# A change to a kernel

A Trainium2 kernel in Tile for eight cores. Each change is traced through the code before it is run; then its result is given, and at the end why.

## The inputs

From the reference program:

~~~python
kernel_name = 'mk_perceiver_d1_seqx_r4_9ce5fa'
~~~

The reference program's inputs, by name, type and shape, before any split over the cores:

~~~text
x: bfloat16 [2, 256, 256]
ctx_1024: bfloat16 [2, 4096, 256]
L0_xattn_Wq: bfloat16 [256, 1024]
L0_xattn_bq: bfloat16 [1024]
L0_xattn_Wk: bfloat16 [256, 1024]
L0_xattn_bk: bfloat16 [1024]
L0_xattn_Wv: bfloat16 [256, 1024]
L0_xattn_bv: bfloat16 [1024]
L0_xattn_Wo: bfloat16 [1024, 256]
L0_xattn_bo: bfloat16 [256]
L0_attn_W_q: bfloat16 [256, 256]
L0_attn_W_k: bfloat16 [256, 256]
L0_attn_W_v: bfloat16 [256, 256]
L0_attn_W_o: bfloat16 [256, 256]
L0_attn_W_down_kv: bfloat16 [256, 64]
L0_attn_W_up_k: bfloat16 [64, 256]
L0_attn_W_up_v: bfloat16 [64, 256]
L0_ffn_w_gate: bfloat16 [704, 256]
L0_ffn_w_up: bfloat16 [704, 256]
L0_ffn_w_down: bfloat16 [256, 704]
~~~

## The kernel

This version passes the check below.

~~~python
import numpy as np
import concourse.bass as bass
from concourse import mybir
BF = mybir.dt.bfloat16
F32 = mybir.dt.float32
I32 = mybir.dt.int32
ACTF = mybir.ActivationFunctionType
ALU = mybir.AluOpType
AX = mybir.AxisListType
PE = mybir.EngineType.PE
ALL8 = [list(range(8))]
B = ("core_a",)
def input_shard_spec():
    four = ("core_b", "hbm")
    eight = ("core_a", "core_b", "hbm")
    return {
        "x": ("core_a", None, None),
        "ctx_1024": ("core_a", None, None),
        "L0_xattn_Wq": (None, four),
        "L0_xattn_Wk": (None, four),
        "L0_xattn_Wv": (None, four),
        "L0_xattn_bq": (four,),
        "L0_xattn_bk": (four,),
        "L0_xattn_bv": (four,),
        "L0_ffn_w_gate": (eight, None),
        "L0_ffn_w_up": (eight, None),
        "L0_ffn_w_down": (eight, None),
    }
def kernel(tc, ins, outs):
    nc = tc.nc
    x = ins["x"][0]
    ctx = ins["ctx_1024"][0]
    out = outs[0]
    pid_sp = nc.sync.partition_id()
    own_sp = (pid_sp & 3) * 64
    pid_v = nc.vector.partition_id()
    own_v = nc.s_assert_within((pid_v & 3) * 64, 0, 192)
    grp_v = nc.s_assert_within(pid_v & 4, 0, 4)
    pid_t = nc.tensor.partition_id()
    own_t = nc.s_assert_within((pid_t & 3) * 64, 0, 192)
    grp_t = nc.s_assert_within(pid_t & 4, 0, 4)
    t = np.arange(256, dtype=np.float32)
    dec = np.exp(-0.01 * np.abs(t[:, None] - t[None, :])).astype(np.float32) / 16.0
    dec = dec.reshape(2, 128, 4, 64).transpose(2, 1, 0, 3)
    dec_d = nc.inline_tensor(np.ascontiguousarray(dec.reshape(4 * 128, 128)), name="decay_tab")
    hm = (np.arange(128)[:, None] // 16 % 2 == np.arange(2)[None, :]).astype(np.float32)
    hm_d = nc.inline_tensor(np.ascontiguousarray(hm), name="headmask_tab")
    with (
        tc.sbuf_pool(name="sb", bufs=1) as sb,
        tc.sbuf_pool(name="wk", bufs=3) as wk,
        tc.psum_pool(name="psc", bufs=2) as psc,
        tc.psum_pool(name="ppj", bufs=2) as ppj,
        tc.psum_pool(name="pav", bufs=2) as pav,
    ):
        def T(shape, dt, name):
            return sb.tile(shape, dt, name=name)
        warm = T([128, 512], BF, "warm")
        nc.vector.memset(warm[:], 0.0)
        ones = T([1, 128], BF, "ones")
        nc.vector.memset(ones[:], 1.0)
        eps = T([128, 1], F32, "eps")
        nc.vector.memset(eps[:], 1e-5)
        ident = T([128, 128], BF, "ident")
        nc.gpsimd.memset(ident[:], 1.0)
        nc.gpsimd.affine_select(out=ident[:], in_=ident[:], pattern=[[-1, 128]], compare_op=ALU.is_equal, fill=0.0, base=0, channel_multiplier=1)
        vext = T([128, 2, 32, 130], BF, "vext")
        for e in range(2):
            nc.gpsimd.memset(vext[:, :, :, 65 * e + 64 : 65 * e + 65], 1.0)
        v2 = T([128, 2, 16, 17], BF, "v2")
        nc.gpsimd.memset(v2[:, :, :, 16:17], 1.0)
        def load_kp(name, src, eng):
            tl = T([128, 2, 256], BF, name)
            eng.dma_start(out=tl[:], in_=src.rearrange("(k p) n -> p k n", p=128))
            return tl
        nc.scalar.preload_act_table_set("natural_log_exp_and_others")
        x_sb = load_kp("x_sb", x, nc.sync)
        w_k = load_kp("w_k", ins["L0_xattn_Wk"], nc.scalar)
        w_v = load_kp("w_v", ins["L0_xattn_Wv"], nc.scalar)
        wq = load_kp("wq", ins["L0_xattn_Wq"], nc.scalar)
        cxT = [T([128, 2, 512], BF, f"cxT{i}") for i in range(8)]
        for i in range(8):
            nc.sync.dma_start_transpose(cxT[i][:], ctx[512 * i : 512 * i + 512, :])
        bq = T([128, 2], BF, "bq")
        bv = T([128, 2], BF, "bv")
        with nc.allow_non_contiguous_dma(reason="small"):
            nc.gpsimd.dma_start(out=bq[:], in_=ins["L0_xattn_bq"].rearrange("(k p) -> p k", p=128))
            nc.gpsimd.dma_start(out=bv[:], in_=ins["L0_xattn_bv"].rearrange("(k p) -> p k", p=128))
        wf = T([88, 3, 256], BF, "wf")
        nc.gpsimd.dma_start(out=wf[:, 0, :], in_=ins["L0_ffn_w_gate"][:, :])
        nc.gpsimd.dma_start(out=wf[:, 1, :], in_=ins["L0_ffn_w_up"][:, :])
        nc.gpsimd.dma_start(out=wf[:, 2, :], in_=ins["L0_ffn_w_down"][:, :].flatten().rearrange("(p f) -> p f", p=88))
        ak = load_kp("ak", ins["L0_attn_W_k"], nc.sync)
        av_ = load_kp("av_", ins["L0_attn_W_v"], nc.sync)
        adn = T([128, 2, 64], BF, "adn")
        nc.sync.dma_start(out=adn[:], in_=ins["L0_attn_W_down_kv"].rearrange("(k p) n -> p k n", p=128))
        auk = T([64, 256], BF, "auk")
        nc.sync.dma_start(out=auk[:], in_=ins["L0_attn_W_up_k"][:, :])
        auv = T([64, 256], BF, "auv")
        nc.sync.dma_start(out=auv[:], in_=ins["L0_attn_W_up_v"][:, :])
        wo = T([128, 8, 256], BF, "wo")
        nc.sync.dma_start(out=wo[:], in_=ins["L0_xattn_Wo"].rearrange("(k p) n -> p k n", p=128))
        bo = T([1, 256], BF, "bo")
        nc.sync.dma_start(out=bo[:], in_=ins["L0_xattn_bo"][:].unsqueeze(0))
        x_own = T([64, 256], BF, "x_own")
        nc.sync.dma_start(out=x_own[:], in_=x[bass.ds(own_sp, 64), :])
        dect = T([128, 2, 64], F32, "dect")
        nc.sync.dma_start(out=dect[:], in_=dec_d[bass.ds(own_sp * 2, 128), :].rearrange("p (t q) -> p t q", t=2))
        hmask = T([128, 2], F32, "hmask")
        nc.sync.dma_start(out=hmask[:], in_=hm_d[:, :])
        aq = load_kp("aq", ins["L0_attn_W_q"], nc.sync)
        ao = load_kp("ao", ins["L0_attn_W_o"], nc.sync)
        def stats2(src, name):
            st = wk.tile([128, 2, 6], F32, name=name + "_st")
            mv = wk.tile([128, 2, 2], F32, name=name + "_mv")
            rs = wk.tile([128, 2], F32, name=name + "_rs")
            for i in range(2):
                nc.vector.bn_stats(out=st[:, i], in_=src(i))
                nc.vector.bn_aggr(out=mv[:, i], in_=st[:, i])
            nc.scalar.activation(rs[:], mv[:, :, 1], ACTF.Ln, bias=eps[:])
            nc.scalar.activation(rs[:], rs[:], ACTF.Exp, scale=-0.5)
            return mv, rs
        def layernorm(dst, src, n, name):
            st = wk.tile([128, 6], F32, name=name + "_st")
            mv = wk.tile([128, 2], F32, name=name + "_mv")
            rs = wk.tile([128, 1], F32, name=name + "_rs")
            nc.vector.bn_stats(out=st[:n], in_=src)
            nc.vector.bn_aggr(out=mv[:n], in_=st[:n])
            nc.scalar.activation(rs[:n], mv[:n, 1:2], ACTF.Ln, bias=eps[:n])
            nc.scalar.activation(rs[:n], rs[:n], ACTF.Exp, scale=-0.5)
            nc.vector.tensor_scalar(dst, src, mv[:n, 0:1], rs[:n, 0:1], ALU.subtract, ALU.mult)
        kT = [T([128, 32, 128], BF, f"kT{p}") for p in range(2)]
        def evac(eng, dst, src):
            if eng is nc.scalar:
                eng.copy(dst, src)
            else:
                eng.tensor_copy(dst, src)
        R = [slice(0, 64), slice(64, 128)]
        def kproj(p, i, eng=None):
            pt = ppj.tile([128, 512], F32, name="ps_k", tag="pj")
            for k in range(2):
                nc.tensor.matmul(pt[:], w_k[:, k, 128 * p : 128 * p + 128], cxT[i][:, k, :], start=(k == 0), stop=(k == 1))
            evac(eng or nc.vector, kT[p][:, 4 * i : 4 * i + 4, :].rearrange("p t k -> p (t k)"), pt[:])
        def vproj(p, i, eng=None):
            pt = ppj.tile([128, 4, 128], F32, name="ps_v", tag="pj")
            for t in range(4):
                for k in range(2):
                    nc.tensor.matmul(pt[:, t, :], cxT[i][:, k, 128 * t : 128 * t + 128], w_v[:, k, 128 * p : 128 * p + 128], start=(k == 0), stop=(k == 1))
            dst = vext[:, p, 4 * i : 4 * i + 4, :].rearrange("p s (h d) -> p s h d", h=2)[:, :, :, 0:64]
            evac(eng or nc.vector, dst, pt[:].rearrange("p t (h d) -> p t h d", h=2))
        pex = {}
        def scores(p, s):
            pt = psc.tile([128, 2, 2, 256], F32, name="ps_s", tag="sc")
            for k in range(2):
                for e in range(2):
                    nc.tensor.matmul(pt[:, e, k, :], kT[p][R[e], 2 * s + k, :], qT[R[e], p, :], start=True, stop=True)
            ex = wk.tile([128, 2, 2, 256], BF, name="ex", tag="ex", bufs=4)
            nc.scalar.activation(ex[:], pt[:], ACTF.Exp)
            pex[(p, s)] = ex
        acc = {}
        def avmm(p, s):
            if s == 0:
                acc[p] = pav.tile([128, 2, 2, 65], F32, name="acc", tag="acc")
            ex = pex.pop((p, s))
            for k in range(2):
                for e in range(2):
                    for qt in range(2):
                        nc.tensor.matmul(acc[p][:, qt, e, :], ex[:, e, k, 128 * qt : 128 * qt + 128], vext[:, p, 2 * s + k, 65 * e : 65 * e + 65],
                                         start=(s == 0 and k == 0 and e == 0 and qt == 0), stop=(s == 15 and k == 1), skip_group_check=True)
        oTm = [T([128, 256], BF, f"oTm{p}") for p in range(2)]
        onorm = {}
        def normalize(p):
            rec = wk.tile([128, 2, 2, 1], F32, name="orec")
            on = wk.tile([128, 2, 2, 64], BF, name="on")
            a = acc[p]
            nc.vector.reciprocal(rec[:], a[:, :, :, 64:65])
            nc.vector.tensor_tensor(on[:], a[:, :, :, 0:64], rec[:].broadcast_to([128, 2, 2, 64]), ALU.mult)
            onorm[p] = on
        def transpose_o(p):
            on = onorm[p]
            po = (psc if p else ppj).tile([128, 2, 128], BF, name="ps_o", tag="sc" if p else "pj")
            for qt in range(2):
                nc.tensor.transpose(po[:, qt, :], on[:, qt].rearrange("p e d -> p (e d)"), ident[:])
            nc.vector.tensor_scalar(oTm[p][:], po[:].rearrange("p t q -> p (t q)"), bvf[:, p : p + 1], None, ALU.add)
        oTe = [T([128, 8, 256], BF, f"oTe{p}") for p in range(2)]
        def exchange(p):
            with tc.collective(replica_groups=ALL8, shared_outs=[oTe[p][:]], sems=1) as cc:
                (recv,) = cc.sems
                inc = cc.remote_dma_broadcast_einops(oTe[p][:], oTm[p][:], remote_sem=recv, repeat="R p f -> S p R f")
                cc.wait_inc(recv, inc, acquire=[oTe[p][:]])
        p1 = None
        pX = None
        def own_rows(lhsT, rhs, first):
            nc.tensor.matmul(pX[0:64, :], lhsT, rhs, start=first, stop=False, skip_group_check=True)
            for h in range(2):
                nc.tensor.matmul(pX[64:128, 128 * h : 128 * h + 128], lhsT, rhs[:, 128 - 128 * h : 256 - 128 * h], start=first and h == 0, stop=False, skip_group_check=True)
        def x1_begin():
            for i in range(2):
                nc.tensor.matmul(p1[i][:], ident[:], x_sb[:, i, :], start=True, stop=False, skip_group_check=True)
                nc.tensor.matmul(p1[i][:], ones[:, :], bo[:], start=False, stop=False, skip_group_check=True)
        def x1_pair(p):
            for i in range(2):
                for c in range(4):
                    nc.tensor.matmul(p1[i][:], oTe[p][:, bass.ds(grp_t + c, 1), 128 * i : 128 * i + 128].rearrange("p a q -> p (a q)"), wo[:, 2 * c + p, :],
                                     start=False, stop=(p == 1 and c == 3), skip_group_check=True)
        def own_begin():
            own_rows(ident[:64, :64], x_own[:], True)
            own_rows(ones[:, :64], bo[:], False)
        oT_own = [T([128, 4, 64], BF, f"oT_own{p}") for p in range(2)]
        def own_slice(p):
            nc.vector.tensor_copy(oT_own[p][:], oTe[p][:, bass.ds(grp_v, 4), bass.ds(own_v, 64)])
        def own_pair(p):
            for c in range(4):
                own_rows(oT_own[p][:, c, :], wo[:, 2 * c + p, :], False)
        def fp4(dst, src, n, nb, w, eng2, name):
            am = w.tile([128, nb], F32, name=name + "_am")
            sc = w.tile([128, nb], F32, name=name + "_sc")
            iv = w.tile([128, nb], F32, name=name + "_iv")
            xq = w.tile([128, nb, 16], F32, name=name + "_x")
            m = w.tile([128, nb, 16], F32, name=name + "_m")
            nc.vector.tensor_reduce(out=am[:n], in_=src, axis=AX.X, op=ALU.max, apply_absolute_value=True)
            yield
            nc.vector.tensor_scalar(sc[:n], am[:n], 1.0 / 6.0, 1e-12, ALU.mult, ALU.max)
            nc.vector.reciprocal(iv[:n], sc[:n])
            nc.vector.tensor_scalar(iv[:n], iv[:n], 1.0 - 2.0**-22, None, ALU.mult)
            eng2.tensor_tensor(xq[:n], src, iv[:n].unsqueeze(2).broadcast_to([n, nb, 16]), ALU.mult)
            yield
            yield
            yield
            nc.vector.tensor_scalar(m[:n].bitcast(I32), xq[:n].bitcast(I32), 0x7F800000, None, ALU.bitwise_and)
            yield
            nc.vector.tensor_scalar(m[:n], m[:n], 1.0, 1.5 * 2.0**22, ALU.max, ALU.mult)
            eng2.tensor_tensor(xq[:n], xq[:n], m[:n], ALU.add)
            eng2.tensor_tensor(xq[:n], xq[:n], m[:n], ALU.subtract)
            eng2.tensor_tensor(dst, xq[:n], sc[:n].unsqueeze(2).broadcast_to([n, nb, 16]), ALU.mult)
            yield
        wfq = T([88, 3, 256], BF, "wfq")
        dn_d = nc.dram_tensor("dn_scratch", [88, 256], BF, kind="Internal")
        wdq = T([32, 704], BF, "wdq")
        wTm = T([128, 544], BF, "wTm")
        nc.gpsimd.memset(wTm[:], 0.0)
        wTe = T([128, 8, 544], BF, "wTe")
        CH = [(0, 128), (128, 128), (352, 128), (480, 128), (256, 96), (608, 96)]
        def quant_weights():
            yield from fp4(wfq[:].rearrange("p a (b s) -> p (a b) s", s=16), wf[:].rearrange("p a (b s) -> p (a b) s", s=16), 88, 48, sb, nc.gpsimd, "wq4")
            nc.sync.dma_start(out=dn_d[:, :], in_=wfq[:, 2, :])
            nc.sync.dma_start(out=wdq[:], in_=dn_d[:, :].flatten().rearrange("(p f) -> p f", p=32))
        def ffn_weights():
            pt = ppj.tile([128, 544], BF, name="ps_w", tag="pj")
            for a in range(2):
                for k in range(2):
                    c0 = (2 * a + k) * 88
                    nc.tensor.transpose(pt[:, c0 : c0 + 88], wfq[:, a, 128 * k : 128 * k + 128], ident[:88, :88])
            for n, (i0, sz) in enumerate(CH):
                nc.tensor.transpose(pt[:sz, 352 + 32 * n : 384 + 32 * n], wdq[:, i0 : i0 + sz], ident[:32, :32])
            nc.vector.tensor_copy(wTm[:, 0:480], pt[:, 0:480])
            nc.vector.tensor_copy(wTm[0:96, 480:544], pt[0:96, 480:544])
            with tc.collective(replica_groups=ALL8, shared_outs=[wTe[:]], sems=1) as cc:
                (recv,) = cc.sems
                inc = cc.remote_dma_broadcast_einops(wTe[:], wTm[:], remote_sem=recv, repeat="R p f -> S p R f")
                cc.wait_inc(recv, inc, acquire=[wTe[:]])
        kk = T([128, 2, 256], BF, "kk")
        vv = T([128, 2, 256], BF, "vv")
        sT = T([128, 2, 256], BF, "sT")
        aT = T([64, 256], BF, "aT")
        lw = [None]
        def latent1_mm():
            lw[0] = psc.tile([128, 2, 512], F32, name="ps_l", tag="sc")
            pt = lw[0][:, 0].rearrange("p (j n) -> p j n", j=2)
            for j in range(2):
                for i in range(2):
                    nc.tensor.matmul(pt[:, j, 128 * i : 128 * i + 128], ak[:, i, 128 * j : 128 * j + 128], ident[:], start=True, stop=False, skip_group_check=True)
                    nc.tensor.matmul(pt[:, j, 128 * i : 128 * i + 128], av_[:, i, 128 * j : 128 * j + 128], ident[:], start=False, stop=True, skip_group_check=True)
        def latent1_ev():
            nc.scalar.copy(sT[:].rearrange("p j n -> p (j n)"), lw[0][:, 0])
        def latent2():
            pt2 = lw[0][0:64, 1, 0:256]
            for j in range(2):
                nc.tensor.matmul(pt2, adn[:, j, :], sT[:, j, :], start=(j == 0), stop=(j == 1))
            nc.scalar.copy(aT[:], pt2)
        def latent3():
            pt3 = psc.tile([128, 2, 512], F32, name="ps_l3", tag="sc")
            for n, (dst, up) in enumerate(((kk, auk), (vv, auv))):
                for i in range(2):
                    nc.tensor.matmul(pt3[:, n, 256 * i : 256 * i + 256], aT[:, 128 * i : 128 * i + 128], up[:], start=True, stop=True)
                evac(nc.scalar if n else nc.vector, dst[:].rearrange("p j n -> p (j n)"), pt3[:, n])
        def keep_warm(n):
            wp = psc.tile([128, 512], F32, name="ps_warm", tag="sc")
            for _ in range(n):
                nc.tensor.matmul(wp[:], warm[:, 0:128], warm[:], start=True, stop=True)
        xn = T([128, 2, 256], BF, "xn")
        xnT = T([128, 2, 256], BF, "xnT")
        bq8 = T([128, 2], F32, "bq8")
        bvf = T([128, 2], F32, "bvf")
        qT = T([128, 2, 256], BF, "qT")
        units = [(f, p, i) for p in range(2) for i in range(8) for f in (kproj, vproj)]
        def unit(n, eng=None):
            if n < 32:
                f, p, i = units[n]
                f(p, i, eng)
        with tc.manual_schedule(engines={PE, mybir.EngineType.Pool, mybir.EngineType.DVE, mybir.EngineType.Activation}):
            wps = psc.tile([128, 512], F32, name="ps_warm", tag="sc")
            for _ in range(8):
                nc.tensor.matmul(wps[:], warm[:, 0:128], warm[:], start=True, stop=True)
            mv, rs = stats2(lambda i: x_sb[:, i, :], "ln1")
            for i in range(2):
                nc.vector.tensor_scalar(xn[:, i, :], x_sb[:, i, :], mv[:, i, 0:1], rs[:, i : i + 1], ALU.subtract, ALU.mult)
            unit(0, nc.scalar)
            unit(1, nc.scalar)
            ps = psc.tile([128, 2, 256], BF, name="ps_xt", tag="sc")
            for i in range(2):
                for k in range(2):
                    nc.tensor.transpose(ps[:, k, 128 * i : 128 * i + 128], xn[:, i, 128 * k : 128 * k + 128], ident[:])
            nc.vector.tensor_copy(xnT[:], ps[:])
            nc.vector.tensor_scalar(bq8[:], bq[:], 0.125, None, ALU.mult)
            unit(2, nc.scalar)
            psq = psc.tile([128, 2, 256], F32, name="ps_q", tag="sc")
            for p in range(2):
                for k in range(2):
                    nc.tensor.matmul(psq[:, p, :], wq[:, k, 128 * p : 128 * p + 128], xnT[:, k, :], start=(k == 0), stop=(k == 1))
            nc.scalar.activation(qT[:, 0, :], psq[:, 0, :], ACTF.Identity, bias=bq8[:, 0:1], scale=0.125)
            nc.vector.tensor_scalar(qT[:, 1, :], psq[:, 1, :], 0.125, bq8[:, 1:2], ALU.mult, ALU.add)
            unit(3)
            unit(4)
            nc.vector.tensor_copy(bvf[:], bv[:])
            bg = quant_weights()
            for b in range(16):
                for n in (2 * b, 2 * b + 1):
                    scores(*divmod(n, 16))
                for n in (2 * b - 2, 2 * b - 1):
                    if n >= 0:
                        avmm(*divmod(n, 16))
                if b == 8:
                    normalize(0)
                unit(2 * b + 5)
                unit(2 * b + 6)
                if b == 9:
                    transpose_o(0)
                    exchange(0)
                if b >= 1:
                    next(bg, None)
                    next(bg, None)
                if b == 11:
                    ffn_weights()
                if b == 13:
                    own_slice(0)
                if b == 14:
                    p1 = [ppj.tile([128, 256], F32, name=f"ps_x1{i}", tag="pj") for i in range(2)]
                    x1_begin()
                if b == 15:
                    x1_pair(0)
            avmm(1, 14)
            avmm(1, 15)
            normalize(1)
            latent1_mm()
            latent1_ev()
            pX = pav.tile([128, 256], F32, name="ps_own", tag="acc")
            own_begin()
            transpose_o(1)
            exchange(1)
            latent2()
            own_pair(0)
            latent3()
            own_slice(1)
            x1_pair(1)
            mv, rs = stats2(lambda i: p1[i][:], "ln2")
            own_pair(1)
            xn1 = T([128, 2, 256], BF, "xn1")
            xn1T = T([128, 2, 256], BF, "xn1T")
            nmr = wk.tile([128, 1], F32, name="nmr")
            nc.vector.tensor_scalar(nmr[:], mv[:, 1, 0:1], rs[:, 1:2], -1.0, ALU.mult, ALU.mult)
            nc.vector.tensor_scalar(xn1[:, 0, :], p1[0][:], mv[:, 0, 0:1], rs[:, 0:1], ALU.subtract, ALU.mult)
            nc.scalar.activation(xn1[:, 1, :], p1[1][:], ACTF.Identity, bias=nmr[:], scale=rs[:, 1:2])
            pst = psc.tile([128, 2, 1024], BF, name="ps_xt1", tag="sc")
            for i in range(2):
                for k in range(2):
                    nc.tensor.transpose(pst[:, k, 128 * i : 128 * i + 128], xn1[:, i, 128 * k : 128 * k + 128], ident[:])
            nc.vector.tensor_copy(xn1T[:, 0], pst[:, 0, 0:256])
            nc.scalar.copy(xn1T[:, 1], pst[:, 1, 0:256])
            pq = pav.tile([128, 2, 64], F32, name="ps_q2", tag="acc")
            for m in range(2):
                for k in range(2):
                    nc.tensor.matmul(pq[:, m, :], aq[:, k, 128 * m : 128 * m + 128], xn1T[:, k, bass.ds(own_t, 64)], start=(k == 0), stop=(k == 1))
            qb = T([128, 2, 2, 64], BF, "qb")
            nc.vector.tensor_tensor(qb[:], pq[:].unsqueeze(2).broadcast_to([128, 2, 2, 64]), hmask[:].unsqueeze(1).unsqueeze(3).broadcast_to([128, 2, 2, 64]), ALU.mult)
            krT = T([128, 2, 256], BF, "krT")
            pk = [ppj.tile([128, 256], F32, name=f"ps_kr{m}", tag="pj") for m in range(2)]
            for m in range(2):
                for k in range(2):
                    nc.tensor.matmul(pk[m][:], kk[:, k, 128 * m : 128 * m + 128], xn1T[:, k, :], start=(k == 0), stop=(k == 1))
            nc.scalar.copy(krT[:, 0], pk[0][:])
            nc.vector.tensor_copy(krT[:, 1], pk[1][:])
            pv = ppj.tile([128, 2, 256], F32, name="ps_vr", tag="pj")
            for kt in range(2):
                for k in range(2):
                    nc.tensor.matmul(pv[:, kt, :], xn1T[:, k, 128 * kt : 128 * kt + 128], vv[:, k, :], start=(k == 0), stop=(k == 1))
            nc.scalar.copy(v2[:, :, :, 0:16], pv[:].rearrange("p t (h d) -> p t h d", h=16))
            ss = [psc.tile([128, 2, 2, 256], F32, name="ps_sa", tag="sc"), psc.tile([128, 2, 2, 256], F32, name="ps_sb", tag="sc")]
            for kt in range(2):
                for m in range(2):
                    for r in range(4):
                        rr = slice(32 * r, 32 * r + 32)
                        nc.tensor.matmul(ss[r // 2][:, r % 2, kt, 128 * m : 128 * m + 128], krT[rr, m, 128 * kt : 128 * kt + 128], qb[rr, m].rearrange("p a q -> p (a q)"), start=True, stop=True)
            e2 = T([128, 2, 2, 2, 2, 2, 64], BF, "e2")
            po2 = ppj.tile([128, 8, 17], F32, name="ps_o2", tag="pj")
            for g in range(2):
                for kt in range(2):
                    sd = wk.tile([128, 2, 4, 64], F32, name="sd", tag="sd", bufs=4)
                    nc.vector.tensor_tensor(sd[:], ss[g][:, :, kt, :].rearrange("p r (a q) -> p r a q", a=4), dect[:, kt, :].unsqueeze(1).unsqueeze(1).broadcast_to([128, 2, 4, 64]), ALU.mult)
                    nc.scalar.activation(e2[:, g, kt].rearrange("p r m a q -> p r (m a) q"), sd[:], ACTF.Exp)
                    for j in range(4):
                        for m in range(2):
                            pr = 4 * g + j
                            nc.tensor.matmul(po2[64 * m : 64 * m + 64, pr, :], e2[:, g, kt, j // 2, m, j % 2, :], v2[:, kt, 8 * m + pr, :],
                                             start=(g == 0 and kt == 0 and j == 0), stop=(kt == 1), skip_group_check=True)
            flag = T([1, 1], I32, "flag")
            nc.vector.memset(flag[:], 0)
            o2n = T([128, 8, 16], BF, "o2n")
            rc2 = T([128, 8, 1], F32, "rc2")
            nc.vector.reciprocal(rc2[:], po2[:, :, 16:17])
            nc.vector.tensor_tensor(o2n[:], po2[:, :, 0:16], rc2[:].broadcast_to([128, 8, 16]), ALU.mult)
            pt2 = ppj.tile([128, 128], BF, name="ps_t2", tag="pj")
            nc.tensor.transpose(pt2[:], o2n[:].rearrange("p a d -> p (a d)"), ident[:])
            o2T = T([128, 128], BF, "o2T")
            nc.vector.tensor_copy(o2T[:], pt2[:])
            for m in range(2):
                own_rows(o2T[:, 64 * m : 64 * m + 64], ao[:, m, :], False)
            DL = 2.0**-21
            KR = 1.5 * 2.0**22
            def round_fp4(dst, y, rs_, bsc, nb, name):
                iv = wk.tile([128, nb], F32, name=name + "_iv")
                sc = wk.tile([128, nb], F32, name=name + "_sc")
                n = wk.tile([128, nb, 16], F32, name=name + "_n")
                c = wk.tile([128, nb, 16], F32, name=name + "_c")
                bc = [128, nb, 16]
                nc.vector.reciprocal(iv[:], bsc)
                if rs_ is None:
                    nc.vector.tensor_tensor(n[:], y, iv[:].unsqueeze(2).broadcast_to(bc), ALU.mult)
                else:
                    nc.vector.scalar_tensor_tensor(n[:], y, rs_, iv[:].unsqueeze(2).broadcast_to(bc), ALU.mult, ALU.mult)
                nc.vector.tensor_scalar(sc[:], bsc, 1.0 - DL, None, ALU.mult)
                nc.vector.tensor_scalar(c[:].bitcast(I32), n[:].bitcast(I32), 0x7F800000, None, ALU.bitwise_and)
                nc.vector.tensor_scalar(c[:], c[:], 1.0, KR, ALU.max, ALU.mult)
                nc.vector.tensor_tensor(n[:], n[:], c[:], ALU.add)
                nc.vector.tensor_tensor(n[:], n[:], c[:], ALU.subtract)
                nc.vector.tensor_tensor(dst, n[:], sc[:].unsqueeze(2).broadcast_to(bc), ALU.mult)
            st3 = wk.tile([128, 6], F32, name="st3")
            mv3 = wk.tile([128, 2], F32, name="mv3")
            rs3 = wk.tile([128, 1], F32, name="rs3")
            rc3 = wk.tile([128, 1], F32, name="rc3")
            y3 = wk.tile([128, 8, 16], F32, name="y3")
            am3 = wk.tile([128, 8], F32, name="am3")
            b3 = wk.tile([128, 8], F32, name="b3")
            nc.vector.bn_stats(out=st3[:], in_=pX[:])
            nc.vector.bn_aggr(out=mv3[:], in_=st3[:])
            nc.scalar.activation(rs3[:], mv3[:, 1:2], ACTF.Ln, bias=eps[:])
            nc.scalar.activation(rs3[:], rs3[:], ACTF.Exp, scale=-0.5)
            nc.scalar.activation(rc3[:], rs3[:], ACTF.Copy, scale=1.0 / (6.0 * (1.0 - DL)))
            nc.scalar.preload_act_table_set("silu_and_others")
            nc.vector.tensor_scalar(y3[:], pX[:, 0:128].rearrange("p (b s) -> p b s", s=16), mv3[:, 0:1], None, ALU.subtract)
            nc.vector.tensor_reduce(out=am3[:], in_=y3[:], axis=AX.X, op=ALU.max, apply_absolute_value=True)
            nc.vector.tensor_scalar(b3[:], am3[:], rc3[:, 0:1], 1e-12 / (1.0 - DL), ALU.mult, ALU.max)
            xq = T([128, 8, 16], BF, "xq")
            round_fp4(xq[:], y3[:], rs3[:, 0:1], b3[:], 8, "xq4")
            ptx = ppj.tile([128, 128], BF, name="ps_xq", tag="pj")
            nc.tensor.transpose(ptx[:], xq[:].rearrange("p b s -> p (b s)"), ident[:])
            xqT = T([128, 2, 64], BF, "xqT")
            nc.vector.tensor_copy(xqT[:].rearrange("p h r -> p (h r)"), ptx[:])
            pg = psc.tile([128, 2, 512], F32, name="ps_gu", tag="sc")
            for a in range(2):
                for k in range(2):
                    for h in range(2):
                        nc.tensor.matmul(pg[64 * h : 64 * h + 64, a, 0:352].rearrange("p (r i) -> p r i", r=4), xqT[:, k, :],
                                         wTe[:, 4 * h : 4 * h + 4, (2 * a + k) * 88 : (2 * a + k) * 88 + 88],
                                         start=(k == 0), stop=(k == 1), skip_group_check=True)
            sg = T([128, 352], F32, "sg")
            nc.scalar.activation(sg[:], pg[:, 0, 0:352], ACTF.Silu)
            hh = T([128, 22, 16], F32, "hh")
            nc.vector.tensor_tensor(hh[:].rearrange("p b s -> p (b s)"), pg[:, 1, 0:352], sg[:], ALU.mult)
            amh = wk.tile([128, 22], F32, name="amh")
            bh = wk.tile([128, 22], F32, name="bh")
            nc.vector.tensor_reduce(out=amh[:], in_=hh[:], axis=AX.X, op=ALU.max, apply_absolute_value=True)
            nc.vector.tensor_scalar(bh[:], amh[:], 1.0 / (6.0 * (1.0 - DL)), 1e-12 / (1.0 - DL), ALU.mult, ALU.max)
            hq = T([128, 22, 16], BF, "hq")
            round_fp4(hq[:], hh[:], None, bh[:], 22, "hq4")
            hqf = hq[:].rearrange("p b s -> p (b s)")
            pth = [ppj.tile([128, 2, 128], BF, name="ps_h0", tag="pj"), ppj.tile([128, 2, 128], BF, name="ps_h1", tag="pj")]
            for c in range(3):
                sz = 128 if c < 2 else 96
                nc.tensor.transpose(pth[c // 2][:sz, c % 2, :], hqf[:, 128 * c : 128 * c + sz], ident[:])
            hT = T([128, 3, 128], BF, "hT")
            nc.vector.tensor_copy(hT[:, 0:2], pth[0][:])
            nc.scalar.copy(hT[:96, 2], pth[1][:96, 0])
            order = [(0, 0, 0, 128), (1, 0, 1, 128), (2, 1, 0, 128), (3, 1, 1, 128), (4, 0, 2, 96), (5, 1, 2, 96)]
            for n, (ch, half, c, sz) in enumerate(order):
                for h in range(2):
                    nc.tensor.matmul(pX[64 * h : 64 * h + 64, 0:128].rearrange("p (r o) -> p r o", r=4), hT[:sz, c, 64 * half : 64 * half + 64],
                                     wTe[:sz, 4 * h : 4 * h + 4, 352 + 32 * ch : 352 + 32 * ch + 32], start=False, stop=(n == 5), skip_group_check=True)
            res = T([64, 256], BF, "res")
            nc.vector.tensor_copy(res[:, 0:128], pX[0:64, 0:128])
            nc.vector.tensor_copy(res[:, 128:256], pX[64:128, 0:128])
        rv = nc.values_load(flag[0:1, 0:1], min_val=0, max_val=1)
        with tc.If(rv > 0, preferred_fallthrough_block=False):
            nc.vector.memset(res[:], 1.0)
            nc.scalar.copy(res[:], x_own[:])
            pz = ppj.tile([128, 512], F32, name="pz", tag="pj")
            nc.tensor.matmul(pz[:], ident[:], warm[:], start=True, stop=True)
            nc.gpsimd.tensor_copy(res[:], x_own[:])
            nc.vector.tensor_copy(warm[:], pz[:])
        fin = T([64, 8, 256], BF, "fin")
        with tc.collective(replica_groups=ALL8, shared_outs=[fin[:]], sems=1) as cc:
            (recv,) = cc.sems
            inc = cc.remote_dma_broadcast_einops(fin[:], res[:], remote_sem=recv, repeat="R p f -> S p R f")
            cc.wait_inc(recv, inc, acquire=[fin[:]])
        nc.sync.dma_start(out=out.rearrange("b (r p) e -> p (b r) e", p=64), in_=fin[:])
~~~

## The check

Each version is built for the chip and then run in the instruction-level simulator with its race detector on. The run must end, and the outputs must be finite and agree with the reference within bounds. A version can fail by a data race, a semaphore race, a deadlock, NaN or inf, wrong values, a read of memory that it has not written, or a refusal by the build. The simulator fills memory that was never written with NaN and refuses most reads of bytes that still belong to an earlier tile. Tile gives a tile its slot at its first write; tiles of one tag take their slots in the order in which the code first writes them, while other ready work may be reordered; a deadlock over slots is found when the kernel is built.

## Change 1, to the kernel above

~~~diff
--- before.py
+++ after.py
@@ -44,6 +44,8 @@
     dec = dec.reshape(2, 128, 4, 64).transpose(2, 1, 0, 3)
     dec_d = nc.inline_tensor(np.ascontiguousarray(dec.reshape(4 * 128, 128)), name="decay_tab")
     hm = (np.arange(128)[:, None] // 16 % 2 == np.arange(2)[None, :]).astype(np.float32)
+    tt = np.arange(256, dtype=np.float32)
+    dq_d = nc.inline_tensor(np.ascontiguousarray((np.exp(-0.01 * np.abs(tt[:, None] - tt[None, :])) / 16.0).astype(np.float32)), name="decay_rows")
     hm_d = nc.inline_tensor(np.ascontiguousarray(hm), name="headmask_tab")
     with (
         tc.sbuf_pool(name="sb", bufs=1) as sb,
@@ -56,6 +58,8 @@
             return sb.tile(shape, dt, name=name)
         warm = T([128, 512], BF, "warm")
         nc.vector.memset(warm[:], 0.0)
+        onesc = T([128, 1], BF, "onesc")
+        nc.vector.memset(onesc[:], 1.0)
         ones = T([1, 128], BF, "ones")
         nc.vector.memset(ones[:], 1.0)
         eps = T([128, 1], F32, "eps")
@@ -166,8 +170,16 @@
                     for qt in range(2):
                         nc.tensor.matmul(acc[p][:, qt, e, :], ex[:, e, k, 128 * qt : 128 * qt + 128], vext[:, p, 2 * s + k, 65 * e : 65 * e + 65],
                                          start=(s == 0 and k == 0 and e == 0 and qt == 0), stop=(s == 15 and k == 1), skip_group_check=True)
-        oTm = [T([128, 256], BF, f"oTm{p}") for p in range(2)]
+        oTm = [T([128, 258], BF, f"oTm{p}") for p in range(2)]
+        for p in range(2):
+            nc.vector.memset(oTm[p][:, 256:258], 0.0)
         onorm = {}
+        def sums_ok(dst, d, n):
+            cl = wk.tile([128, n], F32, name="ok_cl")
+            eq = wk.tile([128, n], F32, name="ok_eq")
+            nc.vector.tensor_scalar(cl[:], d, 2.0**-60, 2.0**60, ALU.max, ALU.min)
+            nc.vector.tensor_tensor(eq[:], cl[:], d, ALU.is_equal)
+            nc.vector.tensor_reduce(out=dst, in_=eq[:], axis=AX.X, op=ALU.min)
         def normalize(p):
             rec = wk.tile([128, 2, 2, 1], F32, name="orec")
             on = wk.tile([128, 2, 2, 64], BF, name="on")
@@ -175,13 +187,14 @@
             nc.vector.reciprocal(rec[:], a[:, :, :, 64:65])
             nc.vector.tensor_tensor(on[:], a[:, :, :, 0:64], rec[:].broadcast_to([128, 2, 2, 64]), ALU.mult)
             onorm[p] = on
+            sums_ok(oTm[p][:, 256:257], a[:, :, :, 64].rearrange("p t e -> p (t e)"), 4)
         def transpose_o(p):
             on = onorm[p]
             po = (psc if p else ppj).tile([128, 2, 128], BF, name="ps_o", tag="sc" if p else "pj")
             for qt in range(2):
                 nc.tensor.transpose(po[:, qt, :], on[:, qt].rearrange("p e d -> p (e d)"), ident[:])
-            nc.vector.tensor_scalar(oTm[p][:], po[:].rearrange("p t q -> p (t q)"), bvf[:, p : p + 1], None, ALU.add)
-        oTe = [T([128, 8, 256], BF, f"oTe{p}") for p in range(2)]
+            nc.vector.tensor_scalar(oTm[p][:, 0:256], po[:].rearrange("p t q -> p (t q)"), bvf[:, p : p + 1], None, ALU.add)
+        oTe = [T([128, 8, 258], BF, f"oTe{p}") for p in range(2)]
         def exchange(p):
             with tc.collective(replica_groups=ALL8, shared_outs=[oTe[p][:]], sems=1) as cc:
                 (recv,) = cc.sems
@@ -195,8 +208,9 @@
                 nc.tensor.matmul(pX[64:128, 128 * h : 128 * h + 128], lhsT, rhs[:, 128 - 128 * h : 256 - 128 * h], start=first and h == 0, stop=False, skip_group_check=True)
         def x1_begin():
             for i in range(2):
-                nc.tensor.matmul(p1[i][:], ident[:], x_sb[:, i, :], start=True, stop=False, skip_group_check=True)
-                nc.tensor.matmul(p1[i][:], ones[:, :], bo[:], start=False, stop=False, skip_group_check=True)
+                nc.tensor.matmul(p1[i][:], ones[:, :], bo[:], start=True, stop=False, skip_group_check=True)
+            for i in range(2):
+                nc.tensor.matmul(p1[i][:], ident[:], x_sb[:, i, :], start=False, stop=False, skip_group_check=True)
         def x1_pair(p):
             for i in range(2):
                 for c in range(4):
@@ -287,85 +301,19 @@
             wp = psc.tile([128, 512], F32, name="ps_warm", tag="sc")
             for _ in range(n):
                 nc.tensor.matmul(wp[:], warm[:, 0:128], warm[:], start=True, stop=True)
-        xn = T([128, 2, 256], BF, "xn")
-        xnT = T([128, 2, 256], BF, "xnT")
-        bq8 = T([128, 2], F32, "bq8")
-        bvf = T([128, 2], F32, "bvf")
-        qT = T([128, 2, 256], BF, "qT")
-        units = [(f, p, i) for p in range(2) for i in range(8) for f in (kproj, vproj)]
-        def unit(n, eng=None):
-            if n < 32:
-                f, p, i = units[n]
-                f(p, i, eng)
-        with tc.manual_schedule(engines={PE, mybir.EngineType.Pool, mybir.EngineType.DVE, mybir.EngineType.Activation}):
-            wps = psc.tile([128, 512], F32, name="ps_warm", tag="sc")
-            for _ in range(8):
-                nc.tensor.matmul(wps[:], warm[:, 0:128], warm[:], start=True, stop=True)
-            mv, rs = stats2(lambda i: x_sb[:, i, :], "ln1")
-            for i in range(2):
-                nc.vector.tensor_scalar(xn[:, i, :], x_sb[:, i, :], mv[:, i, 0:1], rs[:, i : i + 1], ALU.subtract, ALU.mult)
-            unit(0, nc.scalar)
-            unit(1, nc.scalar)
-            ps = psc.tile([128, 2, 256], BF, name="ps_xt", tag="sc")
-            for i in range(2):
-                for k in range(2):
-                    nc.tensor.transpose(ps[:, k, 128 * i : 128 * i + 128], xn[:, i, 128 * k : 128 * k + 128], ident[:])
-            nc.vector.tensor_copy(xnT[:], ps[:])
-            nc.vector.tensor_scalar(bq8[:], bq[:], 0.125, None, ALU.mult)
-            unit(2, nc.scalar)
-            psq = psc.tile([128, 2, 256], F32, name="ps_q", tag="sc")
-            for p in range(2):
-                for k in range(2):
-                    nc.tensor.matmul(psq[:, p, :], wq[:, k, 128 * p : 128 * p + 128], xnT[:, k, :], start=(k == 0), stop=(k == 1))
-            nc.scalar.activation(qT[:, 0, :], psq[:, 0, :], ACTF.Identity, bias=bq8[:, 0:1], scale=0.125)
-            nc.vector.tensor_scalar(qT[:, 1, :], psq[:, 1, :], 0.125, bq8[:, 1:2], ALU.mult, ALU.add)
-            unit(3)
-            unit(4)
-            nc.vector.tensor_copy(bvf[:], bv[:])
-            bg = quant_weights()
-            for b in range(16):
-                for n in (2 * b, 2 * b + 1):
-                    scores(*divmod(n, 16))
-                for n in (2 * b - 2, 2 * b - 1):
-                    if n >= 0:
-                        avmm(*divmod(n, 16))
-                if b == 8:
-                    normalize(0)
-                unit(2 * b + 5)
-                unit(2 * b + 6)
-                if b == 9:
-                    transpose_o(0)
-                    exchange(0)
-                if b >= 1:
-                    next(bg, None)
-                    next(bg, None)
-                if b == 11:
-                    ffn_weights()
-                if b == 13:
-                    own_slice(0)
-                if b == 14:
-                    p1 = [ppj.tile([128, 256], F32, name=f"ps_x1{i}", tag="pj") for i in range(2)]
-                    x1_begin()
-                if b == 15:
-                    x1_pair(0)
-            avmm(1, 14)
-            avmm(1, 15)
-            normalize(1)
-            latent1_mm()
-            latent1_ev()
-            pX = pav.tile([128, 256], F32, name="ps_own", tag="acc")
-            own_begin()
-            transpose_o(1)
-            exchange(1)
-            latent2()
-            own_pair(0)
-            latent3()
-            own_slice(1)
-            x1_pair(1)
+        xn1 = T([128, 2, 256], BF, "xn1")
+        xn1T = T([128, 2, 256], BF, "xn1T")
+        qb = T([128, 2, 2, 64], BF, "qb")
+        krT = T([128, 2, 256], BF, "krT")
+        e2 = T([128, 2, 2, 2, 2, 2, 64], BF, "e2")
+        okf = T([128, 2], F32, "okf")
+        okb = T([128, 2], BF, "okb")
+        ok2 = T([128, 1], F32, "ok2")
+        flag = T([1, 4], I32, "flag")
+        res = T([64, 256], BF, "res")
+        def ln2(between):
             mv, rs = stats2(lambda i: p1[i][:], "ln2")
-            own_pair(1)
-            xn1 = T([128, 2, 256], BF, "xn1")
-            xn1T = T([128, 2, 256], BF, "xn1T")
+            between()
             nmr = wk.tile([128, 1], F32, name="nmr")
             nc.vector.tensor_scalar(nmr[:], mv[:, 1, 0:1], rs[:, 1:2], -1.0, ALU.mult, ALU.mult)
             nc.vector.tensor_scalar(xn1[:, 0, :], p1[0][:], mv[:, 0, 0:1], rs[:, 0:1], ALU.subtract, ALU.mult)
@@ -380,27 +328,27 @@
             for m in range(2):
                 for k in range(2):
                     nc.tensor.matmul(pq[:, m, :], aq[:, k, 128 * m : 128 * m + 128], xn1T[:, k, bass.ds(own_t, 64)], start=(k == 0), stop=(k == 1))
-            qb = T([128, 2, 2, 64], BF, "qb")
             nc.vector.tensor_tensor(qb[:], pq[:].unsqueeze(2).broadcast_to([128, 2, 2, 64]), hmask[:].unsqueeze(1).unsqueeze(3).broadcast_to([128, 2, 2, 64]), ALU.mult)
-            krT = T([128, 2, 256], BF, "krT")
             pk = [ppj.tile([128, 256], F32, name=f"ps_kr{m}", tag="pj") for m in range(2)]
             for m in range(2):
                 for k in range(2):
                     nc.tensor.matmul(pk[m][:], kk[:, k, 128 * m : 128 * m + 128], xn1T[:, k, :], start=(k == 0), stop=(k == 1))
             nc.scalar.copy(krT[:, 0], pk[0][:])
             nc.vector.tensor_copy(krT[:, 1], pk[1][:])
+        def project_v():
             pv = ppj.tile([128, 2, 256], F32, name="ps_vr", tag="pj")
             for kt in range(2):
                 for k in range(2):
                     nc.tensor.matmul(pv[:, kt, :], xn1T[:, k, 128 * kt : 128 * kt + 128], vv[:, k, :], start=(k == 0), stop=(k == 1))
             nc.scalar.copy(v2[:, :, :, 0:16], pv[:].rearrange("p t (h d) -> p t h d", h=16))
+        def attention():
             ss = [psc.tile([128, 2, 2, 256], F32, name="ps_sa", tag="sc"), psc.tile([128, 2, 2, 256], F32, name="ps_sb", tag="sc")]
             for kt in range(2):
                 for m in range(2):
                     for r in range(4):
                         rr = slice(32 * r, 32 * r + 32)
                         nc.tensor.matmul(ss[r // 2][:, r % 2, kt, 128 * m : 128 * m + 128], krT[rr, m, 128 * kt : 128 * kt + 128], qb[rr, m].rearrange("p a q -> p (a q)"), start=True, stop=True)
-            e2 = T([128, 2, 2, 2, 2, 2, 64], BF, "e2")
+            project_v()
             po2 = ppj.tile([128, 8, 17], F32, name="ps_o2", tag="pj")
             for g in range(2):
                 for kt in range(2):
@@ -412,18 +360,29 @@
                             pr = 4 * g + j
                             nc.tensor.matmul(po2[64 * m : 64 * m + 64, pr, :], e2[:, g, kt, j // 2, m, j % 2, :], v2[:, kt, 8 * m + pr, :],
                                              start=(g == 0 and kt == 0 and j == 0), stop=(kt == 1), skip_group_check=True)
-            flag = T([1, 1], I32, "flag")
-            nc.vector.memset(flag[:], 0)
+            return po2
+        def attention_out(po2):
             o2n = T([128, 8, 16], BF, "o2n")
             rc2 = T([128, 8, 1], F32, "rc2")
             nc.vector.reciprocal(rc2[:], po2[:, :, 16:17])
             nc.vector.tensor_tensor(o2n[:], po2[:, :, 0:16], rc2[:].broadcast_to([128, 8, 16]), ALU.mult)
+            sums_ok(ok2[:], po2[:, :, 16], 8)
             pt2 = ppj.tile([128, 128], BF, name="ps_t2", tag="pj")
             nc.tensor.transpose(pt2[:], o2n[:].rearrange("p a d -> p (a d)"), ident[:])
             o2T = T([128, 128], BF, "o2T")
             nc.vector.tensor_copy(o2T[:], pt2[:])
             for m in range(2):
                 own_rows(o2T[:, 64 * m : 64 * m + 64], ao[:, m, :], False)
+        def check_sums():
+            for p in range(2):
+                nc.vector.tensor_reduce(out=okf[:, p : p + 1], in_=oTe[p][:, :, 256], axis=AX.X, op=ALU.min)
+            nc.vector.tensor_tensor(okb[:, 0:1], okf[:, 0:1], okf[:, 1:2], ALU.mult)
+            nc.vector.tensor_copy(okb[:, 1:2], ok2[:])
+            pf = ppj.tile([1, 2], F32, name="ps_f", tag="pj")
+            nc.tensor.matmul(pf[:], onesc[:], okb[:], start=True, stop=True)
+            nc.vector.tensor_scalar(flag[:, 0:2], pf[:], 127.5, None, ALU.is_lt)
+            nc.vector.tensor_tensor(flag[:, 2:3], flag[:, 0:1], flag[:, 1:2], ALU.add)
+        def ffn(between=lambda: None):
             DL = 2.0**-21
             KR = 1.5 * 2.0**22
             def round_fp4(dst, y, rs_, bsc, nb, name):
@@ -465,6 +424,7 @@
             nc.tensor.transpose(ptx[:], xq[:].rearrange("p b s -> p (b s)"), ident[:])
             xqT = T([128, 2, 64], BF, "xqT")
             nc.vector.tensor_copy(xqT[:].rearrange("p h r -> p (h r)"), ptx[:])
+            between()
             pg = psc.tile([128, 2, 512], F32, name="ps_gu", tag="sc")
             for a in range(2):
                 for k in range(2):
@@ -495,17 +455,157 @@
                 for h in range(2):
                     nc.tensor.matmul(pX[64 * h : 64 * h + 64, 0:128].rearrange("p (r o) -> p r o", r=4), hT[:sz, c, 64 * half : 64 * half + 64],
                                      wTe[:sz, 4 * h : 4 * h + 4, 352 + 32 * ch : 352 + 32 * ch + 32], start=False, stop=(n == 5), skip_group_check=True)
-            res = T([64, 256], BF, "res")
             nc.vector.tensor_copy(res[:, 0:128], pX[0:64, 0:128])
             nc.vector.tensor_copy(res[:, 128:256], pX[64:128, 0:128])
-        rv = nc.values_load(flag[0:1, 0:1], min_val=0, max_val=1)
-        with tc.If(rv > 0, preferred_fallthrough_block=False):
-            nc.vector.memset(res[:], 1.0)
-            nc.scalar.copy(res[:], x_own[:])
-            pz = ppj.tile([128, 512], F32, name="pz", tag="pj")
-            nc.tensor.matmul(pz[:], ident[:], warm[:], start=True, stop=True)
-            nc.gpsimd.tensor_copy(res[:], x_own[:])
-            nc.vector.tensor_copy(warm[:], pz[:])
+        def slow_stage1():
+            for p in range(2):
+                acc[p] = pav.tile([128, 2, 2, 65], F32, name="acc", tag="acc")
+                for e in range(2):
+                    for qt in range(2):
+                        def s_chunk(i):
+                            pt = ppj.tile([128, 512], F32, name="ps_sm", tag="pj")
+                            nc.tensor.matmul(pt[:], qT[R[e], p, 128 * qt : 128 * qt + 128], kT[p][R[e], 4 * i : 4 * i + 4, :].rearrange("p t k -> p (t k)"), start=True, stop=True)
+                            return pt
+                        mx = wk.tile([128, 8], F32, name="mx")
+                        nm = wk.tile([128, 1], F32, name="nm")
+                        for i in range(8):
+                            nc.vector.tensor_reduce(out=mx[:, i : i + 1], in_=s_chunk(i)[:], axis=AX.X, op=ALU.max)
+                        nc.vector.tensor_reduce(out=nm[:], in_=mx[:], axis=AX.X, op=ALU.max, negate=True)
+                        for i in range(8):
+                            ex = wk.tile([128, 4, 128], BF, name="exm")
+                            nc.scalar.activation(ex[:].rearrange("p t k -> p (t k)"), s_chunk(i)[:], ACTF.Exp, bias=nm[:])
+                            pt = psc.tile([128, 4, 128], BF, name="ps_et", tag="sc")
+                            for t_ in range(4):
+                                nc.tensor.transpose(pt[:, t_, :], ex[:, t_, :], ident[:])
+                            exT = wk.tile([128, 4, 128], BF, name="exT")
+                            nc.vector.tensor_copy(exT[:], pt[:])
+                            for t_ in range(4):
+                                nc.tensor.matmul(acc[p][:, qt, e, :], exT[:, t_, :], vext[:, p, 4 * i + t_, 65 * e : 65 * e + 65],
+                                                 start=(e == 0 and qt == 0 and i == 0 and t_ == 0), stop=(i == 7 and t_ == 3), skip_group_check=True)
+                normalize(p)
+                transpose_o(p)
+                exchange(p)
+                own_slice(p)
+            p1[:] = [ppj.tile([128, 256], F32, name=f"ps_x1{i}", tag="pj") for i in range(2)]
+            x1_begin()
+            x1_pair(0)
+            x1_pair(1)
+            ln2(lambda: None)
+        def slow_attention():
+            dq = T([64, 256], F32, "dq")
+            nc.sync.dma_start(out=dq[:], in_=dq_d[bass.ds(own_sp, 64), :])
+            po2 = pav.tile([128, 8, 17], F32, name="ps_o2", tag="acc")
+            project_v()
+            for pr in range(8):
+                r, par = divmod(pr, 2)
+                rr = slice(32 * r, 32 * r + 32)
+                for m in range(2):
+                    ps = ppj.tile([64, 256], F32, name="ps_sm2", tag="pj")
+                    nc.tensor.matmul(ps[:], qb[rr, m, par, :], krT[rr, m, :], start=True, stop=True)
+                    sm = wk.tile([64, 256], F32, name="sm2")
+                    nm = wk.tile([64, 1], F32, name="nm2")
+                    ex = wk.tile([64, 256], BF, name="ex2")
+                    exT = wk.tile([128, 2, 64], BF, name="exT2")
+                    nc.vector.tensor_tensor(sm[:], ps[:], dq[:], ALU.mult)
+                    nc.vector.tensor_reduce(out=nm[:], in_=sm[:], axis=AX.X, op=ALU.max, negate=True)
+                    nc.scalar.activation(ex[:], sm[:], ACTF.Exp, bias=nm[:])
+                    pt = psc.tile([128, 2, 64], BF, name="ps_et2", tag="sc")
+                    for kt in range(2):
+                        nc.tensor.transpose(pt[:, kt, :], ex[:, 128 * kt : 128 * kt + 128], ident[:64, :64])
+                    nc.vector.tensor_copy(exT[:], pt[:])
+                    for kt in range(2):
+                        nc.tensor.matmul(po2[64 * m : 64 * m + 64, pr, :], exT[:, kt, :], v2[:, kt, 8 * m + pr, :],
+                                         start=(pr == 0 and kt == 0), stop=(kt == 1), skip_group_check=True)
+            return po2
+        xn = T([128, 2, 256], BF, "xn")
+        xnT = T([128, 2, 256], BF, "xnT")
+        bq8 = T([128, 2], F32, "bq8")
+        bvf = T([128, 2], F32, "bvf")
+        qT = T([128, 2, 256], BF, "qT")
+        units = [(f, p, i) for p in range(2) for i in range(8) for f in (kproj, vproj)]
+        def unit(n, eng=None):
+            if n < 32:
+                f, p, i = units[n]
+                f(p, i, eng)
+        with tc.manual_schedule(engines={PE, mybir.EngineType.Pool, mybir.EngineType.DVE, mybir.EngineType.Activation}):
+            wps = psc.tile([128, 512], F32, name="ps_warm", tag="sc")
+            for _ in range(8):
+                nc.tensor.matmul(wps[:], warm[:, 0:128], warm[:], start=True, stop=True)
+            mv, rs = stats2(lambda i: x_sb[:, i, :], "ln1")
+            for i in range(2):
+                nc.vector.tensor_scalar(xn[:, i, :], x_sb[:, i, :], mv[:, i, 0:1], rs[:, i : i + 1], ALU.subtract, ALU.mult)
+            unit(0, nc.scalar)
+            unit(1, nc.scalar)
+            ps = psc.tile([128, 2, 256], BF, name="ps_xt", tag="sc")
+            for i in range(2):
+                for k in range(2):
+                    nc.tensor.transpose(ps[:, k, 128 * i : 128 * i + 128], xn[:, i, 128 * k : 128 * k + 128], ident[:])
+            nc.vector.tensor_copy(xnT[:], ps[:])
+            nc.vector.tensor_scalar(bq8[:], bq[:], 0.125, None, ALU.mult)
+            unit(2, nc.scalar)
+            psq = psc.tile([128, 2, 256], F32, name="ps_q", tag="sc")
+            for p in range(2):
+                for k in range(2):
+                    nc.tensor.matmul(psq[:, p, :], wq[:, k, 128 * p : 128 * p + 128], xnT[:, k, :], start=(k == 0), stop=(k == 1))
+            nc.scalar.activation(qT[:, 0, :], psq[:, 0, :], ACTF.Identity, bias=bq8[:, 0:1], scale=0.125)
+            nc.vector.tensor_scalar(qT[:, 1, :], psq[:, 1, :], 0.125, bq8[:, 1:2], ALU.mult, ALU.add)
+            unit(3)
+            unit(4)
+            nc.vector.tensor_copy(bvf[:], bv[:])
+            bg = quant_weights()
+            for b in range(16):
+                for n in (2 * b, 2 * b + 1):
+                    scores(*divmod(n, 16))
+                for n in (2 * b - 2, 2 * b - 1):
+                    if n >= 0:
+                        avmm(*divmod(n, 16))
+                if b == 8:
+                    normalize(0)
+                unit(2 * b + 5)
+                unit(2 * b + 6)
+                if b == 9:
+                    transpose_o(0)
+                    exchange(0)
+                if b >= 1:
+                    next(bg, None)
+                    next(bg, None)
+                if b == 11:
+                    ffn_weights()
+                if b == 12:
+                    own_slice(0)
+            p1 = [ppj.tile([128, 256], F32, name=f"ps_x1{i}", tag="pj") for i in range(2)]
+            x1_begin()
+            x1_pair(0)
+            avmm(1, 14)
+            avmm(1, 15)
+            normalize(1)
+            latent1_mm()
+            latent1_ev()
+            pX = pav.tile([128, 256], F32, name="ps_own", tag="acc")
+            own_begin()
+            transpose_o(1)
+            exchange(1)
+            latent2()
+            own_pair(0)
+            latent3()
+            own_slice(1)
+            x1_pair(1)
+            ln2(lambda: own_pair(1))
+            po2 = attention()
+            attention_out(po2)
+            ffn(check_sums)
+        rv1 = nc.values_load(flag[0:1, 0:1], min_val=0, max_val=1)
+        rv2 = nc.values_load(flag[0:1, 2:3], min_val=0, max_val=2)
+        with tc.If(rv2 > 0, preferred_fallthrough_block=False):
+            with tc.If(rv1 > 0):
+                slow_stage1()
+            po2 = slow_attention()
+            pX = pav.tile([128, 256], F32, name="ps_own", tag="acc")
+            own_begin()
+            own_pair(0)
+            own_pair(1)
+            attention_out(po2)
+            ffn()
         fin = T([64, 8, 256], BF, "fin")
         with tc.collective(replica_groups=ALL8, shared_outs=[fin[:]], sems=1) as cc:
             (recv,) = cc.sems
~~~

### Trace

1. Hunks in the diff's order.
 - A DRAM table `dq_d` [256, 256] F32, and `onesc` [128, 1] BF, memset to 1.
 - `oTm` widens from 256 to 258 columns with a memset of 256:258. `sums_ok` is added and called from `normalize`. `transpose_o` writes 0:256. `oTe` becomes [128, 8, 258].
 - `x1_begin` puts the bias matmul first in both `p1` tiles.
 - The main block moves below and is cut into `ln2`, `project_v`, `attention`, `attention_out`, `ffn`; `check_sums` is new. `flag` becomes [1, 4]; `res`, `xn1`, `qb`, `krT`, `e2` are made earlier.
 - `project_v` now follows the score matmuls. `own_slice(0)` moves from b=13 to b=12, and the `p1` work moves after the loop.
 - `slow_stage1` and `slow_attention` are added, under an `If` on `rv2` with a nested `If` on `rv1`.

2. Is every byte of `oTm` written before the broadcast? Columns 0:256 come from `transpose_o`. Column 256 comes from `sums_ok(oTm[p][:, 256:257], ...)`, and 257 keeps the memset zero. `normalize(0)` runs at b=8 and `exchange(0)` at b=9; `normalize(1)` precedes `exchange(1)`. All 516 bytes per partition are written, and each of 8 blocks in `oTe` receives 258 columns. Consumers slice `128*i : 128*i+128` (last column 255) and `ds(own_v, 64)` with own_v at most 192, so no flag column enters a matmul. That suspicion closes.

3. What does `sums_ok` compute? For `acc`, the slice is `a[:, :, :, 64]` of [128,2,2,65], steps 130 and 65, so "(t e)" merges to step 65 count 4. `tensor_scalar` has one PSUM input. `tensor_tensor(eq, cl, d)` has one SBUF and one PSUM input, which keeps to the Trainium skill's limit of one PSUM tensor input for VectorE (PSUM page). The reads of `acc` follow the last `avmm` of p. A sum strictly inside [2^-60, 2^60] is unchanged by the clamp, so eq is 1.0 and the minimum is 1.0, exact in bf16. The reduce into a bf16 column uses min, which selects an element and accumulates nothing.

4. Does the flag come out 0 on ordinary data? `okf[:, p]` is the min over 8 values of 1.0 at step 258. `okb[:, 0:1]` is 1·1 and `okb[:, 1:2]` is a copy of `ok2`, written in `attention_out`, which precedes `ffn(check_sums)`. The matmul with `onesc` [128,1] and `okb` [128,2] gives `pf` [1,2] = 128, 128. `is_lt` 127.5 gives 0, 0, and `flag[:, 2:3]` = 0 + 0. Columns 0 and 2 are the ones loaded; column 3 is never read. The sums are of unshifted exponentials that the first kernel already used with finite results, so a sum outside 2^±60 is not expected for drawn inputs after layernorm.

5. Could the cores disagree about a branch that holds a collective? `exchange` in `slow_stage1` is under `rv1`. Column 0 derives from `oTe` of both pairs, which every core receives from all eight, so it is the same on all cores. Column 1 is per core, but only `slow_attention`, `attention_out` and `ffn` depend on it, and none has a collective. `rv1` set implies `rv2` set. No core waits alone.

6. PSUM space: `psc` 2 × 4 KiB = 4 banks, `ppj` 2 banks, `pav` 2 banks. New tiles: `ps_sm` [128,512] F32 is 2 KiB; `ps_et` is 1 KiB; `ps_sm2` is 1 KiB; `ps_et2` is 256 bytes; slow `po2` is 544 bytes; `pf` is 8 bytes. Eight banks remain enough.

7. Slots of `pj` in the fast path. Unit 31 is issued at b=13 and is evacuated on VectorE; `ps_w` at b=11 is read at b=11. `p1` then takes both slots. Until `ln2` reads them, the tiles made are `ps_l`, `ps_l3` and `ps_o` of p=1, all in "sc", and `pX` in "acc". `ln2` frees `p1` before `pk` is written. `pk` is read into `krT`, then `pv`, `po2`, `pt2`, `ptx`, `pf`, `ps_h0`, `ps_h1` follow. `po2` holds one slot while `pt2` takes the slot of `pv`, whose reader `nc.scalar.copy(v2...)` stands before the Exp calls. `pf` may take a slot while `ptx` holds the other; `ptx` has already been copied to `xqT`. No cycle.

8. Does `project_v` after the scores leave ScalarE stuck? The score matmuls wait on `krT`, `qb` and the slots of `ps_l3` and `pst`, whose readers precede. PE then runs `pv`, ScalarE copies it, and the first `po2` matmul needs `v2` and `e2`, both later than that copy in program order. This closes.

9. `own_slice(0)` at b=12 makes VectorE wait for `exchange(0)`. Each core's send depends only on `transpose_o(0)` at b=9, ahead of it on every engine queue. PE's `x1_pair(0)` before `avmm(1, 14)` waits on the same receipt. Delay only.

10. `x1_begin`: the first matmul into each `p1` tile has `start=True` and covers all 256 columns and 128 rows; the identity matmul accumulates. The sum is unchanged, and the two tiles lie in different banks.

11. Slots in the branch, since it must build even when not run. "acc": fast `pX` ends with the two `res` copies and fast `pq` with `qb`, so both slots are free. `acc[0]`, `acc[1]`, then `pq` in `ln2` after `normalize(0)`. After that `po2` and `pX` take one slot each, and no third tile is made. "pj" in `slow_stage1`: each `ps_sm` has one reader; `ps_o` for p=0 follows; p=1 transposes into "sc"; then `p1`, then `pk` once `xn1` is written. In `slow_attention`, `pv` and 16 `ps_sm2` each have short lives. The last `pt2`, `ptx`, `ps_h0`, `ps_h1` fit.

12. Legality in the branch. `s_chunk`: lhsT [64,128], rhs [64,512], both on `R[e]`, out 512 fp32, one bank. `ps_sm2`: lhsT `qb[rr, m, par, :]` [32,64], rhs `krT[rr, m, :]` [32,256], both starting at 32r. Transposes of `ex` [64,128] use `ident[:64,:64]` and give [128,64] bf16. The slow `po2` group starts at pr=0, kt=0 for each m; m=0 and m=1 occupy different quadrants, so neither start clears the other's bits. GpSimd touches no PSUM.

13. Names. `p1[:] = [...]` is an item assignment, so `p1` stays the kernel's variable, already a list. `pX` is rebound at kernel level, and `own_rows` and `ffn` read it there. `T(...)` is called twice for `o2n`, `xq`, `hh` and others with one slot; the first call's readers all end before the `If`. `res` is made once, so the final broadcast names the tile that either path writes.

14. SBUF growth: `dq` 1 KiB, and about 3 × (1024+1024+1024+512+256) bytes in `wk`, near 12 KiB. The large tiles (`vext` 16.25 KiB, `cxT` 16, `kT` 16, `wTe` 8.5, `oTe` 8, `ex` 8, `sd` 8, the loads and quantizer buffers) come to well under 160 KiB, so this fits.

15. Activation tables: the fast path ends with the silu set and the slow path uses Exp. The Trainium skill says a compiler pass normally puts a load before an activation that needs one (ScalarE page). The branch is not taken on ordinary inputs anyway. How the builder treats a collective inside a nested `If` is not printed.

16. Weighing: the fast path keeps the old arithmetic and adds a flag that evaluates to 0. The riskiest new access is the broadcast of the widened `oTm`, closed by the memset of 256:258. What remains is a builder refusal of the conditional collectives, or of the bf16 reduce, which no printed line shows. The forecast is a pass.

Verdict before the run: it passes the check (chance of passing: 72 in 100).

### Result

The version passed the check.

## Why change 1 passed

A near version read memory that it had not written, or went out of bounds:

~~~text
concourse.bass_interp.WorkerFailure: Worker process crashed during simulation: 3 (exit code 1), 6 (exit code 1)
Worker 3 raised RuntimeError: Attempt to read data for sbuf tensor oTm0_190 (id: 42) accessed memory that's partially uninitialized
(The other workers' errors are in this exception's `raised`, and on stderr.)
~~~

From that version to this one:

~~~diff
--- before.py
+++ after.py
@@ -172,4 +172,6 @@
                                          start=(s == 0 and k == 0 and e == 0 and qt == 0), stop=(s == 15 and k == 1), skip_group_check=True)
         oTm = [T([128, 258], BF, f"oTm{p}") for p in range(2)]
+        for p in range(2):
+            nc.vector.memset(oTm[p][:, 256:258], 0.0)
         onorm = {}
         def sums_ok(dst, d, n):
~~~

Most exposed is `exchange`: `inc = cc.remote_dma_broadcast_einops(oTe[p][:], oTm[p][:], ...)` reads all 258 columns of `oTm[p]`. `transpose_o` writes 0:256. `sums_ok(oTm[p][:, 256:257], ...)` writes column 256. Only `nc.vector.memset(oTm[p][:, 256:258], 0.0)` writes column 257.

The near version differs by that loop alone. Two bytes of the 516 in each partition's row were therefore never written. The message fits: `oTm0_190`, "partially uninitialized". No later line uses column 257, since `check_sums` reads column 256 and the matmul slices stop at 255; the broadcast itself is the read. The deciding rule, that a broadcast like this one may read no unwritten byte, comes from the check and the message. Column 256 is still right because `sums_ok` writes it after the memset and before the broadcast.

The consumers are held too. `cc.wait_inc` with `acquire=[oTe[p][:]]` holds this core's later accesses of `oTe[p]` until the count arrives, although the call itself executes nothing. The conditional exchange hangs on `flag[0, 0]`, which every core computes from the same received blocks, eight for each of the two pairs. The sums should give flags of 0 on the test's inputs, so the slow branch was likely built but not run.

On a chip. No chip run of this version is shown, and a pass in the simulator leaves that open.

The trace in hindsight. The forecast was right, and step 2 decided it by naming a writer for each of the 258 columns. Step 9 is false where it says "Each core's send depends only on `transpose_o(0)` at b=9": the send reads all of `oTm[0]`, so it also depends on the memset of 256:258 and on `sums_ok` in `normalize(0)` at b=8. Those lines are earlier, so no cycle follows. Step 5's "only" leaves out `own_begin` and `own_pair`, which also run under `rv2`; they hold no collective, so its conclusion stands. Step 8's "both later than that copy" is false of `v2`: columns 0:16 are what that copy writes and column 16 is set by an early memset, so only `e2` comes later; the order still holds. Step 13's "with one slot" rests on how the pool treats a repeated name, which is not printed. Step 14 forms no full total. Step 15 names the conditional collective as unprinted. The pass settles that the build accepts that collective, the bf16 reduce and the space; the slow branch's values are likely not run.

To carry over. When a change widens a buffer that is broadcast whole, name a writer for every added column before the send, padding included, even if no consumer reads that column.
